# A change to a kernel

A Trainium2 kernel in raw Bass. Each change is traced through the code before it is run; then its result is given, and at the end why.

## The inputs

From the reference program:

~~~python
kernel_name = 'mk_early_fusion_embed_d1_tok_img256_r4_a2ace6'
~~~

The reference program's inputs, by name, type and shape:

~~~text
x: float32 [8, 64, 64, 64]
x_txt: int32 [8, 128]
L0_tok_Wq: float32 [64, 64]
L0_tok_bq: float32 [64]
L0_tok_Wk: float32 [64, 64]
L0_tok_bk: float32 [64]
L0_tok_Wv: float32 [64, 64]
L0_tok_bv: float32 [64]
L0_tok_Wo: float32 [64, 64]
L0_tok_bo: float32 [64]
L0_txt_shared_embedding: float32 [12504, 64]
L0_txt_hash_weights_table: float32 [25000, 2]
L0_attn_Wf: float32 [64, 512]
L0_attn_Uf: float32 [128, 512]
L0_attn_bf: float32 [512]
L0_attn_Wb: float32 [64, 512]
L0_attn_Ub: float32 [128, 512]
L0_attn_bb: float32 [512]
L0_attn_Wd: float32 [256, 512]
L0_attn_Ud: float32 [128, 512]
L0_attn_bd: float32 [512]
L0_attn_Wo: float32 [128, 64]
L0_attn_bo: float32 [64]
L0_ffn_attention_mask: float32 [8, 1, 1, 1024]
L0_ffn_wr: float32 [64, 1]
L0_ffn_br: float32 [1]
L0_ffn_w1: float32 [64, 256]
L0_ffn_b1: float32 [256]
L0_ffn_w2: float32 [256, 64]
L0_ffn_b2: float32 [64]
~~~

## The kernel

This version passes the check below. Parts that the changes do not touch are left out, as marked.

~~~python
from contextlib import ExitStack
import concourse.bass as bass
from concourse import mybir
F32 = mybir.dt.float32
F16 = mybir.dt.float16
BF16 = mybir.dt.bfloat16
I32 = mybir.dt.int32
ALU = mybir.AluOpType
ACT = mybir.ActivationFunctionType
AX = mybir.AxisListType
B, D, W = 8, 64, 64
GS, NH = 8, 8
T_IMG, T_TXT = (W // GS) ** 2, 128
T = T_IMG + T_TXT
HID = 128
PAIRS = B // 2
STRIPS = W // GS
SC = GS * B
TOK = T * B
CH_T = 16
CC = CH_T * B
CHUNKS = T // CH_T
TXT_CHUNKS = T_TXT // CH_T
IMG_CHUNKS = T_IMG // CH_T
HALF = T // 2
KEEP = max(1, int(0.5 * T)) - 1
EPS = 1e-5
HASH_P, HASH_M, HASH_IC = 100003, 12500, 4
HASH_A = (12345, 20011)
HASH_B = (6789, 54321)
VOCAB = 25000
DIGIT = 128
H_SCALE = 2.0 ** 15
U_SCALE = 2.0 ** 4
SEED_SCALE = 2.0 ** 5
SEED_IDENT = H_SCALE * U_SCALE / SEED_SCALE
Z_ACT = 0.5 / (H_SCALE * U_SCALE)
NEG = -30000.0
ROOT_MAGIC = float(0x5f3759df)
GELU_C, GELU_S = 0.044715, 0.7978845608028654
PA = {}
# ... lines 42 to 48 left out
PA_N = _at
PA_FIRST = PA["Uf"][0]
PB = {}
# ... lines 52 to 56 left out
PB_N = _at
def build(nc, x, ids, table, hashw, packa, packb, out):
    with ExitStack() as ctx:
        def sb(name, shape, dt=F32):
            return ctx.enter_context(nc.sbuf_tensor(name, shape, dt))
        def psum(name):
            return ctx.enter_context(nc.psum_tensor(name, [128, 512], F32))
        def sem(name):
            return ctx.enter_context(nc.semaphore(name))
        ca = sb("ca", [128, PA_N])
        cb = sb("cb", [65, PB_N])
        def A(name, rows=128):
            return ca[0:rows, PA[name][0]:PA[name][1]]
        def Bc(name, rows=D):
            return cb[0:rows, PB[name][0]:PB[name][1]]
        X = sb("X", [128, 2, PAIRS * GS * W])
        Xv = [X[:, s, :].rearrange("q (p w h) -> q p w h", p=PAIRS, w=GS) for s in range(2)]
        Xr = sb("Xr", [128, 2, PAIRS, 4, 128])
        qsum = sb("qsum", [128, STRIPS * PAIRS * GS])
# ... lines 76 to 89 left out
        ctxb = sb("ctxb", [128, PAIRS * GS])
# ... lines 91 to 107 left out
        txt_sq = sb("txt_sq", [128, B, D])
        tmean, tvar, tv_nh, troot, tr1, tr2, t_three = [sb(n, [128, B]) for n in (
            "tmean", "tvar", "tv_nh", "troot", "tr1", "tr2", "t_three")]
# ... lines 111 to 115 left out
        G = sb("G", [128, 2, 5, 16])
# ... lines 117 to 119 left out
        H = sb("H", [128, 16])
# ... lines 121 to 145 left out
        zA, zB, p_small, p_a, p_b, p_x0, p_x1, p_t = [psum(n) for n in (
            "zA", "zB", "p_small", "p_a", "p_b", "p_x0", "p_x1", "p_t")]
# ... lines 148 to 152 left out
        S = {n: sem("s_" + n) for n in (
# ... lines 154 to 161 left out
        WEIGHTS = 18
        ROOTS = 13
        EARLY = IMG_CHUNKS - 1
# ... lines 165 to 168 left out
        def seed_at(d, u):
            return (d * CH_T + (u if d == 0 else CH_T - 1 - u)) * 32
        def half_tokens(h, d):
            return (h if d == 0 else 1 - h) * CH_T // 2
        def seed_half(part, h, d):
            at_ = (d * CH_T + half_tokens(h, d)) * 32
            return seeds[part][:, at_:at_ + CH_T // 2 * 32].rearrange("p (t g b) -> p g t b", g=4, b=B)
        def proj_half(h, d):
            t0 = half_tokens(h, d)
            return p_x[d][:, :].rearrange("p (g t b) -> p g t b", g=4, b=B)[:, :, t0:t0 + CH_T // 2, :]
        def own(i):
            return wrow[0:HALF, i * HALF * B:(i + 1) * HALF * B].rearrange("p (t b) -> p t b", b=B)
        def rival(j, n):
            return wcol[:, 8 * j:8 * j + 8].rearrange("p (o b) -> p o b", o=1).broadcast_to([HALF, n, B])
        def tb(ap):
            return ap[:, :].rearrange("p (t b) -> p t b", b=B)
        def earlier(lo, hi):
            return A("before", HALF)[:, lo:hi].rearrange("p (t o) -> p t o", o=1).broadcast_to([HALF, hi - lo, B])
        STORE_CHUNKS = 3
        BEATS = 7
        def store(queue, c):
            k0, k1 = STORE_CHUNKS * c, STORE_CHUNKS * (c + 1)
            queue.wait_ge(S["fin"], k1)
            queue.dma_start(out[k0 * CC:k1 * CC, :].rearrange("(k p) d -> p k d", p=128),
                            fin[:, k0:k1, :]).then_inc(S["out"], 16)
        @block.sync
        def _(sp):
            def load_strip(n, s):
                sp.dma_start(X[:, s, :].rearrange("q (p n) -> q p n", p=PAIRS),
                             x_dram[bass.ds(n, 1)].rearrange("g q p n -> (g q) p n")).then_inc(s_x[s], 16)
            sp.dma_start(idx_i[:, :], ids).then_inc(s_ids, 16)
            load_strip(0, 0)
# ... lines 201 to 204 left out
            with sp.Fori(1, STRIPS // 2) as i:
                for s in range(2):
                    sp.wait_ge(S["qsum"], 2 * i + s - 1)
                    sp.wait_ge(S["xr"], 2 * i + s - 1)
                    load_strip(2 * i + s, s)
# ... lines 210 to 213 left out
        def _(pool):
# ... lines 215 to 226 left out
            def h_(ins):
                done[0] += 1
                ins.then_inc(S["hash"], 1)
                pool.wait_ge(S["hash"], done[0])
            def mod(val, m):
                h_(pool.tensor_scalar(hq[:, :], val, 1.0 / m, None, ALU.mult))
                h_(pool.tensor_scalar(hm[:, :], hq[:, :], -float(m), None, ALU.mult))
                h_(pool.tensor_tensor(val, val, hm[:, :], ALU.add))
                h_(pool.tensor_scalar(hm[:, :], val, 0.0, float(m), ALU.is_lt, ALU.mult))
                h_(pool.tensor_tensor(val, val, hm[:, :], ALU.add))
                h_(pool.tensor_scalar(hm[:, :], val, float(m), -float(m), ALU.is_ge, ALU.mult))
                h_(pool.tensor_tensor(val, val, hm[:, :], ALU.add))
# ... lines 239 to 260 left out
            for b in range(B):
                for k in range(2):
                    pool.indirect_dma_start(
                        out=emb[:, k, b, :], out_offset=None, in_=table,
                        in_offset=bass.IndirectOffsetOnAxis(ap=hidx[:, k * B + b:k * B + b + 1], axis=0)
                    ).then_inc(S["gath"], 16)
                pool.indirect_dma_start(
                    out=hwt[:, b, :], out_offset=None, in_=hashw,
                    in_offset=bass.IndirectOffsetOnAxis(ap=widx[:, b:b + 1], axis=0)
                ).then_inc(S["gath"], 16)
            wd = [0]
            def w_(ins):
                wd[0] += 1
                ins.then_inc(S["weights"], 1)
            def settle():
                pool.wait_ge(S["weights"], wd[0])
            def g_block(ap, n):
                return ap.rearrange("p (n c) -> p n c", n=n)[:, :, 0:128]
# ... lines 279 to 312 left out
            def each(ap):
                return ap[:, :].rearrange("p (b o) -> p b o", o=1).broadcast_to([128, B, D])
# ... lines 315 to 318 left out
            pool.wait_ge(S["tcen"], 1)
            pool.tensor_tensor(txt_sq[:, :, :], txtn[:, :, :], txtn[:, :, :], ALU.mult).then_inc(S["tsq"], 1)
            pool.wait_ge(S["tseed"], 1)
            for r in range(3):
                for m, (o, a, b, op) in enumerate(((tr1, troot, troot, ALU.mult), (tr2, tr1, tv_nh, ALU.mult),
                                                   (tr1, tr2, t_three, ALU.add), (troot, tr1, troot, ALU.mult))):
                    pool.tensor_tensor(o[:, :], a[:, :], b[:, :], op).then_inc(S["tnewton"], 1)
                    pool.wait_ge(S["tnewton"], 4 * r + m + 1)
            pool.tensor_tensor(txtn[:, :, :], txtn[:, :, :], each(troot), ALU.mult).then_inc(S["txtn"], 1)
            def newton(k):
                pool.wait_ge(S["vseed"], k + 1)
                for r in range(3):
                    for m, (o, a, b, op) in enumerate(((rt, rstd, rstd, ALU.mult), (ru, rt, var_nh, ALU.mult),
                                                       (rt, ru, three_half, ALU.add), (rstd, rt, rstd, ALU.mult))):
                        if 4 * r + m > 0:
                            pool.wait_ge(S["newton"], k * 12 + (4 * r + m))
                        pool.tensor_tensor(o[:, :], a[:, :], b[:, :], op).then_inc(S["newton"], 1)
# ... lines 336 to 340 left out
        def _(pe):
            def mm(o, l, r, start=True, stop=True):
                return pe.matmul(o, l, r, start=start, stop=stop, skip_group_check=True)
            def project(c, d, gates, ahead=False):
                cols = c * CC if d == 0 else (CHUNKS - 1) * CC - c * CC
                for g in gates:
                    last = mm(p_x[d][:, g * CC:g * CC + CC], Bc("Wf" if d == 0 else "Wb", 65)[:, g * 128:g * 128 + 128],
                              xnT[:, bass.ds(cols, CC)])
                if gates[-1] == 3:
                    last.then_inc(proj[d], 1)
            def pixels_out(m, s, e, first=False):
                if e == 0:
                    pe.wait_ge(S["xr"], m + 1)
                if not first:
                    pe.wait_ge(xt_copied[e], (3 - 2 * e) * m)
                for r in XT_ORDER[3 * e:3 + e]:
                    for j in range(4):
                        last = pe.transpose(xt_bank[r][:, j * 128:j * 128 + 128], Xr[:, s, r, j, :], A("ident"))
                    last.then_inc(S["xt_mm"], 1)
            def query(m):
                pe.wait_ge(S["qsum"], m + 1)
                mm(p_small[:, 0:32], A("wq"), qsum[:, bass.ds(m * 32, 32)]).then_inc(S["qp_mm"], 1)
            def query_key(m):
                pe.wait_ge(S["qm"], m + 1)
                pe.wait_ge(xt_copied[0], 3 * m + 1)
                mm(p_a[:, :], A("wk"), qm[:, :]).then_inc(S["qk_mm"], 1)
            def scores(m, s):
                pe.wait_ge(S["qk"], m + 1)
                for p in range(PAIRS):
                    for j in range(4):
                        c = (p * GS + 2 * j) * 16
                        last = mm(p_b[32 * p:32 * p + 32, j * 128:j * 128 + 128], qk[:, c:c + 32], Xr[:, s, p, j, :])
                last.then_inc(S["score_mm"], 1)
            def probs_out(n):
                pe.wait_ge(S["exp"], n + 1)
                for j in range(4):
                    last = pe.transpose(p_t[:, j * 128:j * 128 + 128], prob[:, j * 128:j * 128 + 128], A("ident"))
                last.then_inc(S["pt_mm"], 1)
            def pixel_sums(n, s, next_copied):
                pe.wait_ge(S["pt"], n + 1)
                if next_copied is not None:
                    pe.wait_ge(xt_copied[1], next_copied)
                for p in range(PAIRS):
                    for j in range(4):
                        c = (p * 4 + j) * 128
                        last = mm(zA[32 * p:32 * p + 32, j * 128:j * 128 + 128],
                                  probT[:, j * 128 + 32 * p:j * 128 + 32 * p + 32], xT[:, s, c:c + 128])
                last.then_inc(S["y_mm"], 1)
            def sums_out(n):
                pe.wait_ge(S["yrow"], n + 1)
                for j in range(4):
                    last = pe.transpose(p_t[:, j * 128:j * 128 + 128], yrow[:, j * 128:j * 128 + 128], A("ident"))
                last.then_inc(S["yt_mm"], 1)
            def context(n):
                pe.wait_ge(S["y"], n + 1)
                mm(zB[:, :], A("wv"), ysb[:, :]).then_inc(S["c_mm"], 1)
            def attn_out(n):
                pe.wait_ge(S["ctxb"], n + 1)
                for e in range(2):
                    mm(zB[0:D, 32 * e:32 * e + 32], A(f"wo{e}"), ctxb[:, :], start=(e == 0), stop=False)
                    last = mm(zB[0:D, 32 * e:32 * e + 32], A(f"res{e}"), qsum[:, bass.ds(n * 32, 32)], start=False)
                last.then_inc(S["o_mm"], 1)
            def strips(n, u, first):
                query(n + 1)
                if not first:
                    sums_out(n - 1)
                pixels_out(n + 1, 1 - u, 0)
                if not first:
                    context(n - 1)
                pixels_out(n + 1, 1 - u, 1)
                query_key(n + 1)
                probs_out(n)
                if not first:
                    attn_out(n - 1)
                pixel_sums(n, u, n + 2)
                scores(n + 1, 1 - u)
            pe.wait_ge(s_ca, 16)
            pe.wait_ge(S["wq"], 1)
            pixels_out(0, 0, 0, True)
            pixels_out(0, 0, 1, True)
            query(0)
            query_key(0)
            scores(0, 0)
            strips(0, 0, True)
            with pe.Fori(0, STRIPS // 2 - 1) as i:
                for u in range(2):
                    strips(2 * i + (u + 1), 1 - u, False)
            sums_out(STRIPS - 2)
            pe.wait_ge(S["h1"], STRIPS - 2)
            context(STRIPS - 2)
            pe.wait_ge(xt_copied[0], 3 * STRIPS)
            pe.wait_ge(xt_copied[1], STRIPS)
            pe.wait_ge(S["txt"], 3)
            for b in range(B):
                last = pe.transpose(p_x[b // 4][0:D, (b % 4) * 128:(b % 4) * 128 + 128], txt[:, b, :], A("ident"))
            last.then_inc(S["tt_mm"], 1)
            def centre(c0, c1):
                mm(p_b[:, c0 * CC:c1 * CC], Bc("center"), h1T[:, c0 * CC:c1 * CC]).then_inc(S["cen"], 1)
            def variances(c0, c1):
                for k in range(c0, c1):
                    last = mm(p_small[:, k:k + 1], sqT[:, k * CC:k * CC + CC], Bc("mean")[:, 0:1])
                last.then_inc(S["var"], 1)
            def spread_roots(c0, c1):
                for k in range(c0, c1):
                    last = mm(p_t[:, k * CC:k * CC + CC], rcol[:, k:k + 1].broadcast_to([128, 128]), A("ident"))
                last.then_inc(S["bc_mm"], 1)
            probs_out(STRIPS - 1)
            pe.wait_ge(s_cb, 16)
            pe.wait_ge(S["h1"], 2 * EARLY)
            centre(0, EARLY)
            attn_out(STRIPS - 2)
            pixel_sums(STRIPS - 1, 1, None)
            pe.wait_ge(S["sq"], 1)
            variances(0, EARLY)
            sums_out(STRIPS - 1)
            pe.wait_ge(S["h1"], STRIPS - 1)
            context(STRIPS - 1)
            pe.wait_ge(S["txtn"], 1)
            pe.wait_ge(S["tt_copy"], 2)
            for b in range(B):
                last = pe.transpose(p_x[b // 4][0:D, (b % 4) * 128:(b % 4) * 128 + 128], txtn[:, b, :], A("ident"))
            last.then_inc(S["tn_mm"], 1)
            pe.wait_ge(S["root"], ROOTS)
            spread_roots(0, EARLY)
            attn_out(STRIPS - 1)
            pe.wait_ge(S["weights"], WEIGHTS)
            pe.wait_ge(S["memset"], 5)
            pe.wait_ge(S["tn_copy"], 2)
            project(0, 1, range(4))
            pe.wait_ge(S["xnT"], 1)
            project(0, 0, range(4))
            def last_chunk(u):
                if u == 1:
                    pe.wait_ge(S["h1"], STRIPS)
                    centre(EARLY, IMG_CHUNKS)
                elif u == 3:
                    pe.wait_ge(S["sq"], 2)
                    variances(EARLY, IMG_CHUNKS)
                elif u == 13:
                    pe.wait_ge(S["root"], 2 * ROOTS)
                    spread_roots(EARLY, IMG_CHUNKS)
            def U(part, net, g):
                return part[:, net * 512 + g * 128:net * 512 + g * 128 + 128]
            def z_gfi(d):
                return z_bank[d][:, 0:3 * B].rearrange("p (g b) -> p g b", g=3)
            def z_o(d):
                return zB[:, 8 * d:8 * d + 8]
            def seed(rows, dirs, t):
                pe.wait_ge(S["gates"], t + 1)
                for part in range(2):
                    for d in range(dirs):
                        mm(z_gfi(d), ident16[:, :], rows(part, d)[:, 0:24], start=(part == 0))
                pe.wait_ge(S["ogate"], t + 1)
                for part in range(2):
                    for d in range(dirs):
                        mm(z_o(d), ident16[:, :], rows(part, d)[:, 24:32], start=(part == 0 and d == 0))
            def recur(nets, t):
                z = lambda g, d: z_o(d) if g == 3 else z_gfi(d)[:, g, :]
                def high(gs):
                    for d, net in enumerate(nets):
                        for g in gs:
                            for part in (Ua, Ul):
                                mm(z(g, d), U(part, net, g), ha[:, 8 * d:8 * d + 8], start=False)
                def low(gs, d):
                    for g in gs:
                        last = mm(z(g, d), U(Ua, nets[d], g), hb[:, 8 * d:8 * d + 8], start=False)
                    return last
                pe.wait_ge(S["ha"], t + 1)
# ... lines 509 to 518 left out
            def enc_body(c, ahead, extra=None):
                for u in range(CH_T):
                    if u % 8 == 0:
                        pe.wait_ge(S["seed_b"], 4 * c + (2 + u // 4))
                    seed(lambda part, d: seeds[part][:, seed_at(d, u):seed_at(d, u) + 32], 2, c * CH_T + u)
                    if ahead and 4 <= u < 12:
                        if u == 4:
                            pe.wait_ge(S["seed_b"], 4 * c + 3)
                        project(c + 1, (u - 4) // 4, [u % 4])
                    if extra is not None:
                        extra(u)
                    recur((0, 1), c * CH_T + u)
            enc_body(0, True, last_chunk)
            pe.wait_ge(S["xnT"], 2)
            with pe.Fori(1, CHUNKS - 1) as c:
                enc_body(c, True)
            enc_body(CHUNKS - 1, False)
            pe.wait_ge(S["hb"], T + 1)
            for g in range(4):
                for d in range(2):
                    last = mm(p_t[:, 8 * g:8 * g + 8], A(f"Wd{d}")[:, g * 128:g * 128 + 128], H[:, 8 * d:8 * d + 8],
                              start=(g == 0 and d == 0))
            last.then_inc(S["lat"], 1)
            pe.wait_ge(S["zcs"], 2)
            def mlp(u, k):
                if u == 1:
                    mm(p_t[0:D, 0:CC], A("Wo"), hist[:, :]).then_inc(S["f_mm"], 1)
                elif u == 2:
                    pe.wait_ge(S["h2"], k + 1)
                    mm(p_small[:, 0:CC], Bc("center"), h2[:, :]).then_inc(S["fcen"], 1)
                elif u == 3:
                    pe.wait_ge(S["fsq"], k + 1)
                    mm(p_a[:, 0:1], sq[:, :], Bc("mean")[:, 0:1]).then_inc(S["fvar"], 1)
                elif u == 6:
                    pe.wait_ge(S["newton"], 12 * k + 12)
                    mm(p_a[:, CC:2 * CC], rstd[:, :].broadcast_to([128, 128]), A("ident")).then_inc(S["fbc"], 1)
                elif u in (7, 8):
                    h = u - 7
                    pe.wait_ge(S["xn"], k + 1)
                    mm(p_b[:, h * 128:h * 128 + 128], Bc("w1", 65)[:, h * 128:h * 128 + 128], xn[:, :]).then_inc(S["u_mm"], 1)
                elif u == 9:
                    mm(p_a[:, 256:256 + CC], Bc("wr", 65), xn[:, :]).then_inc(S["r_mm"], 1)
                elif u == 11:
                    pe.wait_ge(S["ug"], k + 1)
                    mm(p_x1[:, 0:CC], A("w2a"), ug[:, 0:128], stop=False)
                elif u == 12:
                    mm(p_x1[:, 0:CC], A("w2b"), ug[:, 128:256], start=False).then_inc(S["y2_mm"], 1)
                elif u == 13:
                    pe.wait_ge(S["bt"], k + 1)
                    pe.wait_ge(S["at"], k + 1)
                    pe.transpose(p_x0[:, 0:CC], parts[:, :], A("ident")).then_inc(S["ab_mm"], 1)
            def dec_body(k, behind, extra={}):
                for u in range(CH_T):
                    seed(lambda part, d: zcs[part][:, :], 1, k * CH_T + (T + u))
                    if behind:
                        mlp(u, k - 1)
                    if u in extra:
                        extra[u]()
                    recur((2,), k * CH_T + (T + u))
            rivals = wrow[0:1, :].rearrange("p (h t b) -> p h t b", h=2, b=B)
            def rival_weights(hf):
                pe.wait_ge(S["wrow"], CHUNKS // 2 * (hf + 1))
                for b in range(B):
                    last = pe.transpose(p_t[0:HALF, 256 + 8 * hf + b:256 + 8 * hf + b + 1], rivals[:, hf, :, b],
                                        A("ident", 1)[:, 0:1])
                last.then_inc(S["wc_mm"], 1)
            dec_body(0, False)
            with pe.Fori(1, CHUNKS - 1) as k:
                dec_body(k, True)
            dec_body(CHUNKS - 1, True, {4: lambda: rival_weights(0)})
            pe.wait_ge(S["hb"], 2 * T + 1)
            for u in range(CH_T):
# ... lines 591 to 596 left out
            for k in range(CHUNKS):
                ih, c = k // (CHUNKS // 2), (k % (CHUNKS // 2)) * CC
                for m, part in enumerate((beats[0][ih], beats[1][ih], tie[ih])):
                    last = mm(p_small[:, k:k + 1], part[:, c:c + CC], ones16[:, 0:1], start=(k == 0 and m == 0))
            last.then_inc(S["rank"], 1)
        @block.scalar
        def _(act):
            def regroup(m, s, loads):
                act.wait_ge(s_x[s], 16 * loads)
                for p in range(PAIRS):
                    last = act.copy(Xr[:, s, p, :, :].rearrange("q j (w c) -> q j w c", c=16),
                                    Xv[s][:, p, :, :].rearrange("q w (j c) -> q j w c", c=16))
                last.then_inc(S["xr"], 1)
            def pixels(m, s, r):
                act.wait_ge(S["xt_mm"], 4 * m + (XT_ORDER.index(r) + 1))
                act.copy(xT[:, s, r * 512:r * 512 + 512], xt_bank[r][:, :]).then_inc(xt_copied[0], 1)
            def query_key(m):
                act.wait_ge(S["qk_mm"], m + 1)
                act.copy(qk[:, :], p_a[:, :]).then_inc(S["qk"], 1)
            def exps(m):
                act.wait_ge(S["negmax"], m + 1)
                for j in range(4):
                    c = j * 128
                    last = act.activation(prob[:, c:c + 128], score[:, c:c + 128], ACT.Exp, bias=negmax[:, j:j + 1],
                                          accum_out=esum[:, j:j + 1])
                last.then_inc(S["exp"], 1)
            def probs(n):
                act.wait_ge(S["pt_mm"], n + 1)
                act.copy(probT[:, :], p_t[:, :]).then_inc(S["pt"], 1)
            def sums(n):
                act.wait_ge(S["y_mm"], n + 1)
                act.wait_ge(S["rsum"], n + 1)
                for j in range(4):
                    last = act.activation(yrow[:, j * 128:j * 128 + 128], zA[:, j * 128:j * 128 + 128], ACT.Copy,
                                          scale=rsum[:, j:j + 1])
                last.then_inc(S["yrow"], 1)
            def sums_by_token(n):
                act.wait_ge(S["yt_mm"], n + 1)
                act.copy(ysb[:, :].rearrange("q (p j c) -> q j p c", p=PAIRS, j=4),
                         p_t[:, :].rearrange("q (j p c) -> q j p c", p=PAIRS, j=4)).then_inc(S["y"], 1)
            def strips(n, u, loads, last):
                pixels(n + 1, 1 - u, 0)
                pixels(n + 1, 1 - u, 1)
                probs(n)
                query_key(n + 1)
                if not last:
                    regroup(n + 2, u, loads)
                sums(n)
                sums_by_token(n)
                if not last:
                    pixels(n + 2, u, 2)
                exps(n + 1)
            regroup(0, 0, 1)
            pixels(0, 0, 2)
            query_key(0)
            pixels(0, 0, 0)
            pixels(0, 0, 1)
            regroup(1, 1, 1)
            pixels(1, 1, 2)
            exps(0)
            with act.Fori(0, STRIPS // 2 - 1) as i:
                for u in range(2):
                    strips(2 * i + u, u, i + 2, False)
            strips(STRIPS - 2, 0, 0, True)
            def squares(q, c0, c1):
                act.wait_ge(S["cen"], q)
                act.activation(sqT[:, c0 * CC:c1 * CC], p_b[0:D, c0 * CC:c1 * CC], ACT.Square).then_inc(S["sq"], 1)
            def roots(q, c0, c1):
                act.wait_ge(S["bc_mm"], q)
                act.copy(spread[:, c0 * CC:c1 * CC], p_t[0:D, c0 * CC:c1 * CC]).then_inc(S["spread"], 1)
            probs(STRIPS - 1)
            squares(1, 0, EARLY)
            act.wait_ge(S["tt_mm"], 1)
            act.copy(tcols[:, 4:8, :], p_x1[0:D, :].rearrange("d (b t) -> d b t", b=4)).then_inc(S["tt_copy"], 1)
            sums(STRIPS - 1)
            sums_by_token(STRIPS - 1)
            act.wait_ge(S["tn_mm"], 1)
            act.copy(tncols[:, 4:8, :], p_x1[0:D, :].rearrange("d (b t) -> d b t", b=4)).then_inc(S["tn_copy"], 1)
            roots(1, 0, EARLY)
            def last_chunk(u):
                if u == 1:
                    squares(2, EARLY, IMG_CHUNKS)
                elif u == 14:
                    roots(2, EARLY, IMG_CHUNKS)
            def seeds_high(c, h, d):
                act.wait_ge(proj[d], c + 1)
                act.copy(seed_half(0, h, d), proj_half(h, d)).then_inc(S["seed_a"], 1)
            def step(t, par, nb):
                def gates(d):
                    return act.activation(G[:, par, 1:4, B * d:B * d + B],
                                          z_bank[d][:, 0:3 * B].rearrange("p (g b) -> p g b", g=3), ACT.Tanh, scale=Z_ACT)
                act.wait_ge(S["zgfi"], t + 1)
                last = gates(0)
                if nb == 2 * B:
                    act.wait_ge(S["zgfi_back"], t + 1)
                    last = gates(1)
                last.then_inc(S["gates"], 1)
                act.wait_ge(S["zo"], t + 1)
                act.activation(G[:, par, 4, 0:nb], zB[:, 0:nb], ACT.Tanh, scale=Z_ACT).then_inc(S["ogate"], 1)
                act.wait_ge(S["cell"], t + 1)
                act.activation(tc[:, 0:nb], G[:, 1 - par, 0, 0:nb], ACT.Tanh, scale=0.5).then_inc(S["tanhc"], 1)
            def enc_body(c, ahead, extra=None):
                for u in range(CH_T):
                    step(c * CH_T + u, u % 2, 2 * B)
                    if extra is not None:
                        extra(u)
                    if u in (0, 2):
                        seeds_high(c, 1, u // 2)
                    elif ahead and u in (9, 12):
                        seeds_high(c + 1, 0, (u - 9) // 3)
            for d in range(2):
                seeds_high(0, 0, d)
            enc_body(0, True, last_chunk)
            with act.Fori(1, CHUNKS - 1) as c:
                enc_body(c, True)
            enc_body(CHUNKS - 1, False)
            def mlp(u, k):
                if u == 1:
                    act.wait_ge(S["fcen"], k + 1)
                    act.activation(sq[:, :], p_small[0:D, 0:CC], ACT.Square).then_inc(S["fsq"], 1)
                    act.copy(cen[:, :], p_small[0:D, 0:CC]).then_inc(S["cenc"], 1)
                elif u == 7:
                    act.wait_ge(S["u_mm"], 2 * k + 2)
                    act.activation(usq[:, :], p_b[:, 0:256], ACT.Square).then_inc(S["usq"], 1)
                elif u == 8:
                    act.wait_ge(S["r_mm"], k + 1)
                    act.copy(wrow[:, bass.ds(k * CC, CC)], p_a[:, 256:256 + CC]).then_inc(S["wrow"], 1)
                elif u == 9:
                    act.wait_ge(S["uin2"], k + 1)
                    act.activation(uth[:, :], uin2[:, :], ACT.Tanh, scale=GELU_S).then_inc(S["uth"], 1)
                elif u == 12:
                    act.wait_ge(S["ab_mm"], k + 1)
                    act.copy(ab[:, bass.ds(k * 128, 128)], p_x0[:, 0:CC]).then_inc(S["ab"], 1)
            def dec_body(k, behind):
                for u in range(CH_T):
                    step(k * CH_T + (T + u), u % 2, B)
                    if behind:
                        mlp(u, k - 1)
            dec_body(0, False)
            with act.Fori(1, CHUNKS) as k:
                dec_body(k, True)
            for u in range(CH_T):
                mlp(u, CHUNKS - 1)
# ... lines 740 to 742 left out
        def _(v):
            def seeds_low(c, h, d):
                v.wait_ge(S["seed_a"], 4 * c + (2 * h + d + 1))
                v.tensor_tensor(seed_half(1, h, d), proj_half(h, d), seed_half(0, h, d), ALU.subtract).then_inc(S["seed_b"], 1)
            hm_b = A("headmask").rearrange("p (o m) -> p o m", o=1).broadcast_to([128, 32, 16])
            def group_sums(m, s, loads):
                v.wait_ge(s_x[s], 16 * loads)
                for p in range(PAIRS):
                    last = v.tensor_reduce(qsum[:, bass.ds(m * 32 + p * GS, GS)],
                                           Xv[s][:, p, :, :].rearrange("q w (g c) -> q g w c", c=GS), AX.XY, ALU.add)
                last.then_inc(S["qsum"], 1)
            def pixels(m, s, r):
                v.wait_ge(S["xt_mm"], 4 * m + (XT_ORDER.index(r) + 1))
                v.tensor_copy(xT[:, s, r * 512:r * 512 + 512], xt_bank[r][:, :]).then_inc(xt_copied[1], 1)
            def query(m):
                v.wait_ge(S["qp_mm"], m + 1)
                v.tensor_scalar(qp[:, :], p_small[:, 0:32], A("bq"), float(D // NH) ** -0.5, ALU.add,
                                ALU.mult).then_inc(S["qp"], 1)
                v.wait_ge(S["qp"], m + 1)
                v.tensor_tensor(qm[:, :].rearrange("p (n m) -> p n m", m=16),
                                qp[:, :].rearrange("p (n o) -> p n o", o=1).broadcast_to([128, 32, 16]), hm_b,
                                ALU.mult).then_inc(S["qm"], 1)
            def maxima(m):
                v.wait_ge(S["score_mm"], m + 1)
                v.tensor_tensor(score[:, :], p_b[:, :], A("groupmask"), ALU.add).then_inc(S["score"], 1)
                v.wait_ge(S["score"], m + 1)
                v.tensor_reduce(negmax[:, :], score[:, :].rearrange("p (j m) -> p j m", j=4), AX.X, ALU.max,
                                negate=True).then_inc(S["negmax"], 1)
            def recips(m):
                v.wait_ge(S["exp"], m + 1)
                v.reciprocal(rsum[:, :], esum[:, :]).then_inc(S["rsum"], 1)
            def context_own(n):
                v.wait_ge(S["c_mm"], n + 1)
                v.tensor_tensor(cmask[:, :].rearrange("p (n m) -> p n m", m=16),
                                zB[:, :].rearrange("p (n m) -> p n m", m=16), hm_b, ALU.mult).then_inc(S["cmask"], 1)
            def context(n):
                v.wait_ge(S["cmask"], n + 1)
                v.tensor_reduce(ctxv[:, :], cmask[:, :].rearrange("p (n m) -> p n m", m=16), AX.X,
                                ALU.add).then_inc(S["ctxv"], 1)
                v.wait_ge(S["ctxv"], n + 1)
                v.tensor_scalar(ctxb[:, :], ctxv[:, :], A("bv"), None, ALU.add).then_inc(S["ctxb"], 1)
            def tokens(n):
                v.wait_ge(S["o_mm"], n + 1)
                v.tensor_scalar(h1T[:, bass.ds(n * SC, SC)].rearrange("d (g p e) -> d e p g", p=PAIRS, e=2),
                                zB[0:D, 0:64].rearrange("d (e p g) -> d e p g", e=2, p=PAIRS),
                                Bc("bo"), None, ALU.add).then_inc(S["h1"], 1)
            def strips(n, u, loads, last):
                if not last:
                    group_sums(n + 2, u, loads)
                maxima(n + 1)
                if not last:
                    query(n + 2)
                context_own(n)
                context(n)
                if not last:
                    pixels(n + 2, u, 3)
                recips(n + 1)
                tokens(n)
            v.wait_ge(s_ca, 16)
            v.tensor_scalar(A("wq"), A("wq"), 1.0 / (GS * GS), None, ALU.mult).then_inc(S["wq"], 1)
            group_sums(0, 0, 1)
            pixels(0, 0, 3)
            query(0)
            group_sums(1, 1, 1)
            maxima(0)
            query(1)
            recips(0)
            pixels(1, 1, 3)
            v.wait_ge(s_cb, 16)
            with v.Fori(0, STRIPS // 2 - 1) as i:
                for u in range(2):
                    strips(2 * i + u, u, i + 2, False)
            v.wait_ge(S["txt"], 3)
            v.tensor_reduce(tmean[:, :], txt[:, :, :], AX.X, ALU.add).then_inc(S["tsum"], 1)
            strips(STRIPS - 2, 0, 0, True)
            v.wait_ge(S["tsq"], 1)
            v.tensor_reduce(tvar[:, :], txt_sq[:, :, :], AX.X, ALU.add).then_inc(S["tvar"], 1)
            v.wait_ge(S["tvar"], 1)
            v.tensor_scalar(tvar[:, :], tvar[:, :], 1.0 / D, EPS, ALU.mult, ALU.add).then_inc(S["tvar"], 1)
            v.wait_ge(S["tvar"], 2)
            v.tensor_scalar(tr2[:, :].bitcast(I32), tvar[:, :].bitcast(I32), 1, None,
                            ALU.logical_shift_right).then_inc(S["tvar"], 1)
            v.tensor_scalar(tv_nh[:, :], tvar[:, :], -0.5, None, ALU.mult)
            v.wait_ge(S["tvar"], 3)
            v.tensor_scalar(troot[:, :].bitcast(I32), tr2[:, :].bitcast(I32), -1.0, ROOT_MAGIC, ALU.mult,
                            ALU.add).then_inc(S["tseed"], 1)
            v.wait_ge(S["tt_mm"], 1)
            v.tensor_copy(tcols[:, 0:4, :], p_x0[0:D, :].rearrange("d (b t) -> d b t", b=4)).then_inc(S["tt_copy"], 1)
            rd = [0]
            def r_(ins):
                rd[0] += 1
                ins.then_inc(S["root"], 1)
            def root():
                v.wait_ge(S["root"], rd[0])
            def root_guess(q, c0, c1):
                c = slice(c0, c1)
                v.wait_ge(S["var"], q)
                r_(v.tensor_scalar(vcol[:, c], p_small[:, c], EPS, None, ALU.add))
                r_(v.tensor_scalar(vhalf[:, c], p_small[:, c], EPS, -0.5, ALU.add, ALU.mult))
                root()
                r_(v.tensor_scalar(rtmp[:, c].bitcast(I32), vcol[:, c].bitcast(I32), 1, None, ALU.logical_shift_right))
                root()
                r_(v.tensor_scalar(rcol[:, c].bitcast(I32), rtmp[:, c].bitcast(I32), -1.0, ROOT_MAGIC, ALU.mult, ALU.add))
                root()
            def root_better(c0, c1):
                c = slice(c0, c1)
                r_(v.tensor_tensor(rtmp[:, c], rcol[:, c], rcol[:, c], ALU.mult))
                root()
                r_(v.tensor_tensor(rtmp[:, c], rtmp[:, c], vhalf[:, c], ALU.mult))
                root()
                r_(v.scalar_tensor_tensor(rcol[:, c], rtmp[:, c], 1.5, rcol[:, c], ALU.add, ALU.mult))
                root()
            def normalised(q, c0, c1):
                c = slice(c0 * CC, c1 * CC)
                v.wait_ge(S["spread"], q)
                v.tensor_tensor(xnT[0:D, c], p_b[0:D, c], spread[:, c], ALU.mult).then_inc(S["xnT"], 1)
            root_guess(1, 0, EARLY)
            for _ in range(3):
                root_better(0, EARLY)
            assert rd[0] == ROOTS
            context_own(STRIPS - 1)
            context(STRIPS - 1)
            v.wait_ge(S["tn_mm"], 1)
            v.tensor_copy(tncols[:, 0:4, :], p_x0[0:D, :].rearrange("d (b t) -> d b t", b=4)).then_inc(S["tn_copy"], 1)
            normalised(1, 0, EARLY)
            tokens(STRIPS - 1)
            def last_chunk(u):
                if u == 2:
                    root_guess(2, EARLY, IMG_CHUNKS)
                elif u in (4, 5, 6):
                    root_better(EARLY, IMG_CHUNKS)
                elif u == 15:
                    normalised(2, EARLY, IMG_CHUNKS)
            def step(t, par, nb, h_out):
                v.wait_ge(S["gates"], t + 2)
                v.scalar_tensor_tensor(prod[:, :, 0:nb], G[:, par, 2:4, 0:nb], 1.0, G[:, par, 0:2, 0:nb], ALU.add,
                                       ALU.mult).then_inc(S["prod"], 1)
                v.wait_ge(S["prod"], t + 1)
                v.scalar_tensor_tensor(G[:, 1 - par, 0, 0:nb], prod[:, 0, 0:nb], 0.5, prod[:, 1, 0:nb], ALU.mult,
                                       ALU.add).then_inc(S["cell"], 1)
                v.wait_ge(S["ogate"], t + 2)
                v.tensor_scalar(osc[:, 0:nb], G[:, par, 4, 0:nb], 1.0, 0.5 * H_SCALE, ALU.add,
                                ALU.mult).then_inc(S["osc"], 1)
                v.wait_ge(S["tanhc"], t + 1)
                v.wait_ge(S["osc"], t + 1)
                v.tensor_tensor(ha[:, 0:nb], osc[:, 0:nb], tc[:, 0:nb], ALU.mult).then_inc(S["ha"], 1)
                v.tensor_tensor(h_out, osc[:, 0:nb], tc[:, 0:nb], ALU.mult).then_inc(S["hfull"], 1)
                v.wait_ge(S["hfull"], t + 1)
                v.tensor_tensor(hb[:, 0:nb], h_out, ha[:, 0:nb], ALU.subtract).then_inc(S["hb"], 1)
            def enc_body(c, ahead, extra=None):
                for u in range(CH_T):
                    step(c * CH_T + u, u % 2, 2 * B, H[:, :])
                    if extra is not None:
                        extra(u)
                    if u in (1, 3):
                        seeds_low(c, 1, u // 2)
                    elif ahead and u in (10, 13):
                        seeds_low(c + 1, 0, (u - 10) // 3)
            v.wait_ge(S["memset"], 5)
            for d in range(2):
                seeds_low(0, 0, d)
            enc_body(0, True, last_chunk)
            with v.Fori(1, CHUNKS - 1) as c:
                enc_body(c, True)
            enc_body(CHUNKS - 1, False)
            v.wait_ge(S["lat"], 1)
            v.tensor_tensor(zc[:, :].rearrange("p (g b) -> p g b", g=4), p_t[:, 0:32].rearrange("p (g b) -> p g b", g=4),
# ... lines 910 to 917 left out
            def mlp(u, k):
                if u == 0:
                    v.wait_ge(S["f_mm"], k + 1)
                    v.scalar_tensor_tensor(h2[:, :], p_t[0:D, 0:CC], Bc("boA"), h1T[:, bass.ds(k * CC, CC)], ALU.add,
                                           ALU.add).then_inc(S["h2"], 1)
                elif u == 2:
                    v.wait_ge(S["fvar"], k + 1)
                    v.tensor_scalar(var[:, :], p_a[:, 0:1], EPS, None, ALU.add).then_inc(S["varp"], 1)
                    v.tensor_scalar(var_nh[:, :], p_a[:, 0:1], EPS, -0.5, ALU.add, ALU.mult)
                    v.wait_ge(S["varp"], 2 * k + 1)
                    v.tensor_scalar(ru[:, :].bitcast(I32), var[:, :].bitcast(I32), 1, None,
                                    ALU.logical_shift_right).then_inc(S["varp"], 1)
                    v.wait_ge(S["varp"], 2 * k + 2)
                    v.tensor_scalar(rstd[:, :].bitcast(I32), ru[:, :].bitcast(I32), -1.0, ROOT_MAGIC, ALU.mult,
                                    ALU.add).then_inc(S["vseed"], 1)
                elif u == 5:
                    v.wait_ge(S["fbc"], k + 1)
                    v.wait_ge(S["cenc"], k + 1)
                    v.tensor_tensor(xn[0:D, :], p_a[0:D, CC:2 * CC], cen[:, :], ALU.mult).then_inc(S["xn"], 1)
                elif u == 6:
                    v.wait_ge(S["xn"], k + 1)
                    v.tensor_tensor(parts[0:D, :], h2[:, :], xn[0:D, :], ALU.add).then_inc(S["at"], 1)
                elif u == 7:
                    v.wait_ge(S["usq"], k + 1)
                    v.tensor_scalar(uin[:, :], usq[:, :], GELU_C, 1.0, ALU.mult, ALU.add).then_inc(S["uin"], 1)
                elif u == 8:
                    v.wait_ge(S["uin"], k + 1)
                    v.tensor_tensor(uin2[:, :], uin[:, :], p_b[:, 0:256], ALU.mult).then_inc(S["uin2"], 1)
                elif u == 9:
                    v.wait_ge(S["uth"], k + 1)
                    v.scalar_tensor_tensor(ug[:, :], uth[:, :], 1.0, p_b[:, 0:256], ALU.add, ALU.mult).then_inc(S["ug"], 1)
                elif u == 11:
                    v.wait_ge(S["y2_mm"], k + 1)
                    v.wait_ge(S["wrow"], k + 1)
                    v.scalar_tensor_tensor(parts[D:128, :], p_x1[D:128, 0:CC], A("b2")[D:128, :],
                                           wrow[D:128, bass.ds(k * CC, CC)], ALU.add, ALU.mult).then_inc(S["bt"], 1)
            def dec_body(k, behind, extra=None):
                for u in range(CH_T):
                    step(k * CH_T + (T + u), u % 2, B, H[:, 0:B] if u == 0 else hist[:, u * B:u * B + B])
                    if behind:
                        mlp(u, k - 1)
                    if u == 1:
                        v.tensor_copy(hist[:, 0:B], H[:, 0:B]).then_inc(S["first_h"], 1)
                    if extra is not None:
                        extra(u)
            def rival_columns(hf):
                v.wait_ge(S["wc_mm"], hf + 1)
                v.tensor_copy(wcol[:, 8 * hf:8 * hf + 8], p_t[0:HALF, 256 + 8 * hf:256 + 8 * hf + 8]).then_inc(S["wcol"], 1)
            def compare(dst, i, j, op, lo=0, hi=HALF):
                return v.tensor_tensor(tb(dst)[:, lo:hi, :], own(i)[:, lo:hi, :],
                                       rival(j, hi - lo), op)
            def ties(j, lo=0, hi=HALF):
                return v.tensor_tensor(tb(tie[j])[:, lo:hi, :], tb(equal[j])[:, lo:hi, :], earlier(lo, hi), ALU.mult)
            def first_half_ranks(u):
                mid = HALF // 2
                if u == 4:
                    rival_columns(0)
                elif u == 5:
                    v.wait_ge(S["wcol"], 1)
                    compare(equal[0], 0, 0, ALU.is_equal, 0, mid).then_inc(S["equal"], 1)
                elif u == 10:
                    compare(equal[0], 0, 0, ALU.is_equal, mid, HALF).then_inc(S["equal"], 1)
                elif u in (12, 13):
                    h = u - 12
                    compare(beats[0][0], 0, 0, ALU.is_lt, mid * h, mid * (h + 1)).then_inc(S["beats"], 1)
                elif u in (14, 15):
                    h = u - 14
                    v.wait_ge(S["equal"], 2)
                    ties(0, mid * h, mid * (h + 1)).then_inc(S["beats"], 1)
            dec_body(0, False)
            with v.Fori(1, CHUNKS - 1) as k:
                dec_body(k, True)
            dec_body(CHUNKS - 1, True, first_half_ranks)
            for u in range(CH_T):
                mlp(u, CHUNKS - 1)
# ... lines 993 to 999 left out
            v.wait_ge(S["rank"], 1)
            v.tensor_scalar(keep[:, :], p_small[:, 0:CHUNKS], KEEP - 0.5, None, ALU.is_lt).then_inc(S["keep"], 1)
            v.wait_ge(S["keep"], 1)
            abv = ab[:, :].rearrange("p (k s d) -> p k s d", k=CHUNKS, s=2)
# ... lines 1004 to 1006 left out
def kernel(**inputs):
# ... lines 1008 to 1013 left out
    def put(name, val):
        val = np.asarray(val, f)
        pa[:val.shape[0], PA[name][0]:PA[name][1]] = val
    def putb(name, val):
        val = np.asarray(val, f)
        pb[:val.shape[0], PB[name][0]:PB[name][1]] = val
    def diagonal(m):
        z = np.zeros((128, 128), f)
        z[:64, :64] = m
        z[64:, 64:] = m
        return z
    def gates(m):
        m = m.reshape(m.shape[0], 4, HID)
        return np.concatenate([m[:, k] for k in (2, 1, 0, 3)], axis=1)
    def twice(v):
        return np.concatenate([v, v])[:, None]
# ... lines 1030 to 1035 left out
        wo, res = np.zeros((128, D), f), np.zeros((128, D), f)
# ... lines 1037 to 1056 left out
    putb("center", np.tile(np.eye(D) - 1.0 / D, 2))
# ... lines 1058 to 1073 left out
    aps = [nc.dram_tensor(n, a.shape, mybir.dt.from_np(a.dtype), kind="ExternalInput").ap() for n, a in arrays.items()]
    out = nc.dram_tensor("out", (TOK, D), F32, kind="ExternalOutput").ap()
# ... lines 1076 to 1080 left out
~~~

## The check

Each version is built for the chip and then run in the instruction-level simulator with its race detector on. The run must end, and the outputs must be finite and agree with the reference within bounds. A version can fail by a data race, a semaphore race, a deadlock, NaN or inf, wrong values, a read of memory that it has not written, or a refusal by the build. The simulator fills memory that was never written with NaN and refuses most reads of bytes that still belong to an earlier tile.

## Change 1, to the kernel above

~~~diff
--- before.py
+++ after.py
@@ -462,7 +462,6 @@
             last.then_inc(S["tn_mm"], 1)
             pe.wait_ge(S["root"], ROOTS)
             spread_roots(0, EARLY)
-            attn_out(STRIPS - 1)
             pe.wait_ge(S["weights"], WEIGHTS)
             pe.wait_ge(S["memset"], 5)
             pe.wait_ge(S["tn_copy"], 2)
@@ -470,10 +469,12 @@
             pe.wait_ge(S["xnT"], 1)
             project(0, 0, range(4))
             def last_chunk(u):
-                if u == 1:
+                if u == 0:
+                    attn_out(STRIPS - 1)
+                elif u == 2:
                     pe.wait_ge(S["h1"], STRIPS)
                     centre(EARLY, IMG_CHUNKS)
-                elif u == 3:
+                elif u == 4:
                     pe.wait_ge(S["sq"], 2)
                     variances(EARLY, IMG_CHUNKS)
                 elif u == 13:
@@ -674,7 +675,7 @@
             act.copy(tncols[:, 4:8, :], p_x1[0:D, :].rearrange("d (b t) -> d b t", b=4)).then_inc(S["tn_copy"], 1)
             roots(1, 0, EARLY)
             def last_chunk(u):
-                if u == 1:
+                if u == 2:
                     squares(2, EARLY, IMG_CHUNKS)
                 elif u == 14:
                     roots(2, EARLY, IMG_CHUNKS)
@@ -786,7 +787,7 @@
                 v.tensor_scalar(h1T[:, bass.ds(n * SC, SC)].rearrange("d (g p e) -> d e p g", p=PAIRS, e=2),
                                 zB[0:D, 0:64].rearrange("d (e p g) -> d e p g", e=2, p=PAIRS),
                                 Bc("bo"), None, ALU.add).then_inc(S["h1"], 1)
-            def strips(n, u, loads, last):
+            def strips(n, u, loads, last, beside=None):
                 if not last:
                     group_sums(n + 2, u, loads)
                 maxima(n + 1)
@@ -797,6 +798,8 @@
                 if not last:
                     pixels(n + 2, u, 3)
                 recips(n + 1)
+                if beside is not None:
+                    beside()
                 tokens(n)
             v.wait_ge(s_ca, 16)
             v.tensor_scalar(A("wq"), A("wq"), 1.0 / (GS * GS), None, ALU.mult).then_inc(S["wq"], 1)
@@ -812,20 +815,21 @@
             with v.Fori(0, STRIPS // 2 - 1) as i:
                 for u in range(2):
                     strips(2 * i + u, u, i + 2, False)
+            def text_variances():
+                v.wait_ge(S["tsq"], 1)
+                v.tensor_reduce(tvar[:, :], txt_sq[:, :, :], AX.X, ALU.add).then_inc(S["tvar"], 1)
+                v.wait_ge(S["tvar"], 1)
+                v.tensor_scalar(tvar[:, :], tvar[:, :], 1.0 / D, EPS, ALU.mult, ALU.add).then_inc(S["tvar"], 1)
+                v.wait_ge(S["tvar"], 2)
+                v.tensor_scalar(tr2[:, :].bitcast(I32), tvar[:, :].bitcast(I32), 1, None,
+                                ALU.logical_shift_right).then_inc(S["tvar"], 1)
+                v.tensor_scalar(tv_nh[:, :], tvar[:, :], -0.5, None, ALU.mult)
+                v.wait_ge(S["tvar"], 3)
+                v.tensor_scalar(troot[:, :].bitcast(I32), tr2[:, :].bitcast(I32), -1.0, ROOT_MAGIC, ALU.mult,
+                                ALU.add).then_inc(S["tseed"], 1)
             v.wait_ge(S["txt"], 3)
             v.tensor_reduce(tmean[:, :], txt[:, :, :], AX.X, ALU.add).then_inc(S["tsum"], 1)
-            strips(STRIPS - 2, 0, 0, True)
-            v.wait_ge(S["tsq"], 1)
-            v.tensor_reduce(tvar[:, :], txt_sq[:, :, :], AX.X, ALU.add).then_inc(S["tvar"], 1)
-            v.wait_ge(S["tvar"], 1)
-            v.tensor_scalar(tvar[:, :], tvar[:, :], 1.0 / D, EPS, ALU.mult, ALU.add).then_inc(S["tvar"], 1)
-            v.wait_ge(S["tvar"], 2)
-            v.tensor_scalar(tr2[:, :].bitcast(I32), tvar[:, :].bitcast(I32), 1, None,
-                            ALU.logical_shift_right).then_inc(S["tvar"], 1)
-            v.tensor_scalar(tv_nh[:, :], tvar[:, :], -0.5, None, ALU.mult)
-            v.wait_ge(S["tvar"], 3)
-            v.tensor_scalar(troot[:, :].bitcast(I32), tr2[:, :].bitcast(I32), -1.0, ROOT_MAGIC, ALU.mult,
-                            ALU.add).then_inc(S["tseed"], 1)
+            strips(STRIPS - 2, 0, 0, True, text_variances)
             v.wait_ge(S["tt_mm"], 1)
             v.tensor_copy(tcols[:, 0:4, :], p_x0[0:D, :].rearrange("d (b t) -> d b t", b=4)).then_inc(S["tt_copy"], 1)
             rd = [0]
@@ -861,15 +865,16 @@
                 root_better(0, EARLY)
             assert rd[0] == ROOTS
             context_own(STRIPS - 1)
-            context(STRIPS - 1)
             v.wait_ge(S["tn_mm"], 1)
             v.tensor_copy(tncols[:, 0:4, :], p_x0[0:D, :].rearrange("d (b t) -> d b t", b=4)).then_inc(S["tn_copy"], 1)
             normalised(1, 0, EARLY)
-            tokens(STRIPS - 1)
+            context(STRIPS - 1)
             def last_chunk(u):
-                if u == 2:
+                if u == 0:
+                    tokens(STRIPS - 1)
+                elif u == 4:
                     root_guess(2, EARLY, IMG_CHUNKS)
-                elif u in (4, 5, 6):
+                elif u in (5, 6, 7):
                     root_better(EARLY, IMG_CHUNKS)
                 elif u == 15:
                     normalised(2, EARLY, IMG_CHUNKS)
~~~

### Trace

1. The hunks, in order.
- PE: `attn_out(STRIPS - 1)` leaves its place after `spread_roots(0, EARLY)`. It touches zB columns 0:64, `ctxb`, `o_mm`.
- PE `last_chunk`: `attn_out(7)` goes to u=0, `centre(3, 4)` from u=1 to u=2, `variances(3, 4)` from u=3 to u=4. These touch zB, p_b, p_small, `h1`, `cen`, `sq`, `var`.
- ACT `last_chunk`: `squares(2, 3, 4)` from u=1 to u=2.
- DVE `strips` gains a hook `beside`, called between `recips(n + 1)` and `tokens(n)`.
- DVE: the text variance block becomes `text_variances`, run inside `strips(6, ...)` before `tokens(6)`. It touches `tsq`, `tvar`, `tseed`.
- DVE: `context(7)` moves behind `normalised(1, 0, EARLY)`; `tokens(7)` goes to u=0, `root_guess` to u=4, `root_better` to u=5, 6, 7.

2. Constants: STRIPS=8, IMG_CHUNKS=4, EARLY=3, ROOTS=13. In PE `enc_body` each step is `seed(...)`, projections for 4 ≤ u < 12, `extra(u)`, `recur`. In DVE `enc_body` each step is `step(...)`, then `extra(u)`. No operand, shape or allocation is new.

3. Does the earlier `text_variances` close a cycle? It waits `tsq` ≥ 1. Pool raises `tsq` after `pool.wait_ge(S["tcen"], 1)`; the lines that raise `tcen` are left out. DVE raises `tsum` before `strips(6)` in both versions. The effect is that `tokens(6)`, which brings `h1` to 7, now follows `tsq`. The PE waiter is `pe.wait_ge(S["h1"], STRIPS - 1)` before `context(7)`, and no printed Pool line before the `tsq` increment waits on a PE semaphore. `tseed` now comes earlier, which only releases Pool's Newton loop sooner. The printed lines show no cycle here.

4. Who writes zB around step 0? `z_o(d)` is `zB[:, 8 * d:8 * d + 8]`, so columns 0:16 on 128 partitions. PE order at u=0:
- `seed`, t=0: `mm(z_o(d), ident16, rows(part, d)[:, 24:32], start=(part == 0 and d == 0))`, four matmuls into zB[:, 0:16].
- `attn_out(7)`: waits `ctxb` ≥ 8, then `mm(zB[0:D, 32 * e:32 * e + 32], A(f"wo{e}"), ctxb, start=(e == 0), stop=False)` and the `res` matmul, last one raising `o_mm` to 8.
- `recur((0, 1), 0)`: gate 3 goes to `z_o(d)` with `start=False`.
Columns 0:32 of partitions 0:64 for e=0 contain z_o columns 0:16. The Trainium skill, page "PSUM — Partial Sum Buffer", states that matmuls start and complete in program order, and that a first matmul clears the written bits of the bank on its quadrants and overwrites. So `attn_out(7)` replaces the output-gate seed of step 0 on partitions 0:64, and its own matmuls set the bits again on columns 0:64.

5. What does `recur` then add to? `high` and `low` are defined in print with `start=False` into `z(g, d)`; the calls and the increments of `zo` and `zgfi` stand in the left-out lines of `recur`. ACT reads `zB[:, 0:nb]` with nb=16 after `act.wait_ge(S["zo"], t + 1)`. On partitions 0:64 it receives the attention output plus the recurrent term instead of the seed plus the recurrent term. Values stay finite, since Tanh follows. Gate o of step 0 is wrong on 64 partitions on every schedule.

6. When does DVE read the attention output? `tokens(7)` now follows `step(0, 0, 16, H)`. That step waits `ogate` ≥ 2 and `tanhc` ≥ 1. With t=0, `t + 2` is 2 while ACT's step 0 gives one increment; PE's `seed` waits `gates` ≥ t+1 = 1 at t=0 before any ACT step, so one initial increment is issued in left-out lines, and the same holds for `ogate`. Thus `ogate` = 2 means ACT has read zB for step 0, after `recur(0)` wrote it. `tokens(7)` therefore reads `zB[0:D, 0:64]` with the recurrent term of step 0 added in columns 0:16. If the initial `ha` and `hb` are zero that term is zero; the memsets are left out, so this point stays open.

7. Is that read ordered against the next PE write? DVE step 0 ends with increments of `ha`, `hfull`, `hb`; then `tokens(7)`: `v.wait_ge(S["o_mm"], 8)`, already met, and the `tensor_scalar` on `zB[0:D, 0:64]` that raises `h1` to 8. PE at u=1 runs `seed` with t=1: `pe.wait_ge(S["gates"], 2)`, then `pe.wait_ge(S["ogate"], 2)`, then `mm(z_o(0), ..., start=True)` into zB[:, 0:8]. Both waits are met by ACT's step 0 alone. The waits on `seed_b` stand at u=0, 4 and 8, none at u=1. The wait on `h1` ≥ 8 sits at u=2, after `seed` for t=1, `recur(1)` and `seed` for t=2. Nothing in `seed(1)` depends on `tokens(7)`, and `tokens(7)` depends on nothing after `recur(0)` on PE. The write of zB[0:64, 0:16] by `seed(1)` and the DVE read of the same bytes are unordered. In practice `seed(1)` is released at `ogate` = 2 while DVE still has to pass `tanhc`, so the write probably lands first and `h1T` columns 448:512 take seed values. The same skill page adds that two engines on one bank and quadrant at once raise a collision error.

8. How was it ordered before? `tokens(7)` ran on DVE before `seeds_low(0, 0, d)`, which raises `seed_b` to 2, and PE waits `seed_b` ≥ 2 at u=0 before `seed(0)`. The read now comes after that increment, so the cover is gone.

9. Does `seed(0)` overrun `context_own(7)`, the read of all of zB? It precedes `seeds_low(0, 0, d)` on DVE, and `context(7)` waits `cmask` ≥ 8 before them, so `pe.wait_ge(S["seed_b"], 2)` covers it. `ctxb` reaches 8 in `context(7)`, before DVE's encoder, so `attn_out(7)` at u=0 does not block. The write of `ctxb` for strip 7 follows `c_mm` = 8, which PE issues after `attn_out(6)`.

10. Deadlock in the shifted chain?
- PE u=2 waits `h1` ≥ 8; DVE gives it after step 0, which needs only `recur(0)`.
- ACT u=2 `squares` runs after `step(2)` and waits `cen` ≥ 2; PE's `centre` precedes `recur(2)`, which ACT's step 2 needs.
- PE u=4 waits `sq` ≥ 2, given after ACT step 2.
- DVE u=4 `root_guess` waits `var` ≥ 2; PE's `variances` precedes `recur(4)`.
- `root`: 13 + 4 + 3·3 = 26 by u=7; PE waits 26 at u=13.
Every wait is met by work that lies earlier on the other queue.

11. p_b and p_small: `centre(3, 4)` writes p_b columns 384:512 after `xnT` ≥ 1 has passed, `variances` writes p_small column 3 after `root` ≥ 13. Both earlier readers are finished by those waits.

12. Weighing. The run has no cycle and no new operand to refuse. The overwritten seed of step 4 is on one engine in program order and shows only as wrong values at the final comparison. The unordered pair of step 7, `seed(1)` writing zB[:, 0:16] and `tokens(7)` reading it, exists on every schedule and is met early in the first encoder chunk, long before outputs are compared. The forecast is that the race detector stops the run on zB; wrong values rank second.

Verdict before the run: it fails with a data race (chance of passing: 2 in 100).

### Result

The version failed with a data race.

~~~text
PsumBankConflict: PSUM bank conflict (core 0): DVE READ(zB) and the earlier PE WRITE(zB) both use PSUM bank 1, partitions 0-31, and nothing orders them: the earlier instruction is PE instruction #575 and engine DVE is only synchronized with PE instructions through #567.
Prior Instruction I-829 :  PE Matmult out=[dt.float32@zB_set+8:[[512, 128], [1, 8]]] in=[dt.float16@seeds1_set+984:[[1024, 128], [1, 8]], dt.float16@ident16_set:[[128, 128], [1, 128]]] start_tensor_calc=False stop_tensor_calc=True tile_size=(128, 128) tile_position=(0, 0) 
Current Instruction I-4878 : DVE TensorScalarPtr wait:S[s_o_mm]>=8 out=[dt.float32@h1T_set+448:[[1536, 64], [1, 2], [2, 4], [8, 8]]] in=[dt.float32@zB_set:[[512, 64], [1, 64]], dt.float32@cb_set+256:[[1666, 64], [1, 1]]] op0=AluOpType.add reverse0=False op1=AluOpType.bypass reverse1=False apply_transpose=False is_tensor_scalar_addr=False is_scalar_tensor_tensor=False is_tensor_tensor_scan=False negate_second_output=False  update:S[s_h1]++1
~~~

## Trying a fix

Step 7 found this: DVE I-4878 is `tokens(7)` reading zB; PE #575 (I-829, seeds1+984) is `seed(1)` writing columns 8:16, and DVE is synchronized only through #567. A private bank also cures step 4's overwritten seed. p_small is free until `variances(3, 4)`, behind `h1` ≥ 8.

~~~diff
--- before.py
+++ after.py
@@ -395,9 +395,9 @@
                 pe.wait_ge(S["y"], n + 1)
                 mm(zB[:, :], A("wv"), ysb[:, :]).then_inc(S["c_mm"], 1)
-            def attn_out(n):
+            def attn_out(n, bank=zB):
                 pe.wait_ge(S["ctxb"], n + 1)
                 for e in range(2):
-                    mm(zB[0:D, 32 * e:32 * e + 32], A(f"wo{e}"), ctxb[:, :], start=(e == 0), stop=False)
-                    last = mm(zB[0:D, 32 * e:32 * e + 32], A(f"res{e}"), qsum[:, bass.ds(n * 32, 32)], start=False)
+                    mm(bank[0:D, 32 * e:32 * e + 32], A(f"wo{e}"), ctxb[:, :], start=(e == 0), stop=False)
+                    last = mm(bank[0:D, 32 * e:32 * e + 32], A(f"res{e}"), qsum[:, bass.ds(n * 32, 32)], start=False)
                 last.then_inc(S["o_mm"], 1)
             def strips(n, u, first):
@@ -471,5 +471,5 @@
             def last_chunk(u):
                 if u == 0:
-                    attn_out(STRIPS - 1)
+                    attn_out(STRIPS - 1, p_small)
                 elif u == 2:
                     pe.wait_ge(S["h1"], STRIPS)
@@ -783,8 +783,8 @@
                 v.wait_ge(S["ctxv"], n + 1)
                 v.tensor_scalar(ctxb[:, :], ctxv[:, :], A("bv"), None, ALU.add).then_inc(S["ctxb"], 1)
-            def tokens(n):
+            def tokens(n, bank=zB):
                 v.wait_ge(S["o_mm"], n + 1)
                 v.tensor_scalar(h1T[:, bass.ds(n * SC, SC)].rearrange("d (g p e) -> d e p g", p=PAIRS, e=2),
-                                zB[0:D, 0:64].rearrange("d (e p g) -> d e p g", e=2, p=PAIRS),
+                                bank[0:D, 0:64].rearrange("d (e p g) -> d e p g", e=2, p=PAIRS),
                                 Bc("bo"), None, ALU.add).then_inc(S["h1"], 1)
             def strips(n, u, loads, last, beside=None):
@@ -872,5 +872,5 @@
             def last_chunk(u):
                 if u == 0:
-                    tokens(STRIPS - 1)
+                    tokens(STRIPS - 1, p_small)
                 elif u == 4:
                     root_guess(2, EARLY, IMG_CHUNKS)
~~~

The PE write to p_small follows `root` ≥ 13, hence DVE's last read of columns 0:3. `tokens(7)` follows `o_mm` ≥ 8, and the next p_small write, at u=4, follows `h1` ≥ 8. The seed in zB stays whole. The risk is a left-out use of p_small, for instance as a gate bank; that is unlikely, since `variances(3, 4)` already clears its written bits between `seed` and `recur`. No count changes. Chance of passing: 91 in 100.

The patched version passed the check.

The run confirms that both accesses through p_small are ordered and that the values agree; it was not run on a chip. The patch cures the fault and adds no wait. `attn_out(7)` and `tokens(7)` stay at u=0, so it gives up no part of the change; its price is 64 columns of p_small, held until `h1` reaches 8. That no left-out line uses p_small meanwhile was inferred from `variances(3, 4)`; the pass supports it.

## Why change 1 failed

The rule is in the message and in the Trainium skill, "PSUM — Partial Sum Buffer": two engines on one bank and quadrant need a semaphore between them. In the original, `tokens(7)` preceded `seeds_low(0, 0, d)`, and PE waited `seed_b` ≥ 2 before the first `seed`.

A chip would be harmed too: overlapping accesses collide, and a `seed` that lands first replaces attention output (not run).

The trace in hindsight. The forecast was right, by the real cause. Step 7 decided it, and step 8 named the lost cover. One statement in step 7 is false: "`h1T` columns 448:512 take seed values". `z_o` overlaps only zB columns 0:16, so 16 of those 64 columns are affected. Steps 3, 5 and 6 rested on left-out lines (`tcen`, the calls in `recur`, the initial `gates` and `ogate` increments). The patched version keeps the same waits and ends, which settles the cycle doubt of steps 3 and 10 in the simulator. The second fault, the overwritten seed of step 4, was never run alone; it is absent from the patched version, where `attn_out(7)` no longer writes zB. Whether the initial `ha` and `hb` are zero stays open, but `tokens(7)` no longer depends on it.

To carry over. When a matmul and its evacuating read are moved into a later phase, list who uses that PSUM bank in the new phase, and find the wait that stands between the moved read and the next matmul into the bank.
